# A change to a kernel

A Trainium2 kernel in Tile. Each change is traced through the code before it is run; then its result is given, and at the end why.

## The inputs

From the reference program:

~~~python
kernel_name = 'mk_conv_attn_hybrid_d2_conv_nchw256_b1f00c'
~~~

The reference program's inputs, by name, type and shape:

~~~text
x: float32 [4, 256, 64, 64]
L0_conv_w_in: float32 [256, 256]
L0_conv_w_out: float32 [256, 256]
L0_conv_w_gate: float32 [256, 256]
L0_conv_b_gate: float32 [256]
L0_conv_ln_g: float32 [256]
L0_conv_ln_b: float32 [256]
L0_conv_m_in_w: float32 [1024, 256]
L0_conv_m_conv_w: float32 [512, 4]
L0_conv_m_conv_b: float32 [512]
L0_conv_m_xproj_w: float32 [48, 512]
L0_conv_m_dt_w: float32 [512, 16]
L0_conv_m_dt_b: float32 [512]
L0_conv_m_Alog: float32 [512, 16]
L0_conv_m_D: float32 [512]
L0_conv_m_out_w: float32 [256, 512]
L1_attn_W_in: float32 [1160, 256]
L1_attn_conv_w: float32 [640, 4]
L1_attn_conv_b: float32 [640]
L1_attn_dt_bias: float32 [8]
L1_attn_A_log: float32 [8]
L1_attn_Dp: float32 [8]
L1_attn_gnorm_w: float32 [512]
L1_attn_norm_w: float32 [256]
L1_attn_W_out: float32 [256, 512]
L1_ffn_gate_w: float32 [256, 8]
L1_ffn_gate_b: float32 [8]
L1_ffn_w1: float32 [8, 256, 1024]
L1_ffn_b1: float32 [8, 1024]
L1_ffn_w2: float32 [8, 1024, 256]
L1_ffn_b2: float32 [8, 256]
~~~

## The kernel

This version passes the check below. Parts that the changes do not touch are left out, as marked.

~~~python
from bisect import insort
from contextlib import ExitStack
from heapq import heappop, heappush
import numpy as np
import concourse.bass as bass
import concourse.tile as tile
from concourse import mybir
from concourse.masks import make_identity
from concourse._compat import with_exitstack
F32 = mybir.dt.float32
U32 = mybir.dt.uint32
AF = mybir.ActivationFunctionType
ALU = mybir.AluOpType
AX = mybir.AxisListType
PSUM = bass.MemoryType.PSUM
DRAM = bass.MemoryType.DRAM
P = 128
T = 256
Q = 128
NS = T // Q
C = 256
DI = 512
KC = C // P
KD = DI // P
NST = 16
SQ = 4
R = P // SQ
NG = DI // R
DTR = 16
NH = 8
HD = 64
N2 = 64
TAPS = 4
DTK = 32
NE = 8
FF = 1024
KF = FF // P
FRONT0 = -25
MID0 = -16
TAIL, SSD, BACK = 18, 29, 37
AHEAD = 4
SHIFT = {}
TOK = 4
ROW = TOK + C
class Part:
    def __init__(self, root, steps, like, box):
        self.root, self.steps, self.like, self.box = root, steps, like, box
    @property
    def shape(self):
        return self.like.shape
    def _then(self, step, like, box=None):
        return Part(self.root, self.steps + (step,), like, box or self.box)
    def __getitem__(self, key):
        keys = key if isinstance(key, tuple) else (key,)
        box = None
        if not self.steps:
            box, dim = [], 0
            for k in keys:
                if k is None:
                    continue
                n = self.like.shape[dim]
                dim += 1
                lo, hi, step = k.indices(n) if isinstance(k, slice) else (k, k + 1, 1)
                box.append((lo, hi))
            box = tuple(box)
        return self._then(lambda t: t[key], self.like[key], box)
    def to_broadcast(self, shape):
        return self._then(lambda t: t.to_broadcast(shape), np.broadcast_to(self.like, shape))
    def partition_broadcast(self, n):
        return self._then(lambda t: t.partition_broadcast(n), np.broadcast_to(self.like[None], (n, *self.like.shape)))
    def rearrange(self, how, **sizes):
        return self._then(lambda t: t.rearrange(how, **sizes), self.like)
    def flat(self):
        names = " ".join("abcd"[: len(self.shape) - 1])
        like = np.broadcast_to(self.like.flat[0], (self.shape[0], self.like.size // self.shape[0]))
        return self._then(lambda t: t.rearrange(f"p {names} -> p ({names})"), like)
    def place(self):
        t = self.root.place()
        for step in self.steps:
            t = step(t)
        return t
    def meets(self, box):
        return all(a[0] < b[1] and b[0] < a[1] for a, b in zip(self.box or (), box or ()))
class Root:
    def __init__(self, ring, depth, make, psum):
        self.ring, self.depth, self.make, self.psum = ring, depth, make, psum
        self.tile = self.first = None
        self.seen = []
        self.left = 0
        self.until = 0.0
        self.begun = ring is None
        self.lasting = False
    def place(self):
        if self.tile is None:
            self.tile = self.make()
        return self.tile
class Op:
    def __init__(self, seq, engine, slot, step):
        self.seq, self.engine, self.slot, self.step = seq, engine, slot, step
        self.calls, self.weight, self.lag = [], 0.0, 0.0
        self.port = self.scan = self.ride = self.any_set = False
        self.set = None
        self.behind = self.issued = None
        self.deps, self.users, self.roots = set(), [], []
        self.start = self.end = None
def placed(v):
    return v.place() if isinstance(v, Part) else v
class Plan:
    SIGNAL = {"DVE": 0.13, "ACT": 0.19, "PE": 0.21, "POOL": 0.12}
    BEHIND = {"DVE": .17, "ACT": 0.14, "PE": 0.0, "POOL": 0.13}
    LANES = 8
    SPARE = {}
    PATIENCE = 4.0
    def __init__(self, tc):
        self.tc, self.nc = tc, tc.nc
        self.ops = []
        self.slot(0)
        self.open = None
        self.scans = []
    def tile(self, make, shape, ring, depth, psum=False):
        return Part(Root(ring, depth, make, psum), (), np.broadcast_to(np.float32(0), shape), None)
    def fixed(self, ap):
        p = Part(Root(None, 0, None, False), (), np.broadcast_to(np.float32(0), ap.shape), None)
        p.root.tile = ap
        return p
    def slot(self, n, step=0):
        self.now, self.step = n + step, step
    def note(self, engine, weight, f, args, kw, outs, ins, join=None, lag=0.0, port=False, ride=False):
        op = self.ops[-1] if join is not None and self.open == (join, self.now) else None
        if op is None:
            op = Op(len(self.ops), engine, self.now, self.step)
            self.ops.append(op)
        self.open = (join, self.now) if join is not None else None
        op.calls.append((f, args, kw))
        op.weight += weight
        op.lag = max(op.lag, lag)
        op.port, op.ride = op.port or port, op.ride or ride
        for parts, writes in ((ins, False), (outs, True)):
            for p in parts:
                if not isinstance(p, Part):
                    continue
                root = p.root
                if root not in op.roots:
                    op.roots.append(root)
                    root.left += 1
                    root.first = root.first or op
                for other, wrote, box in root.seen:
                    if other is not op and (writes or wrote) and p.meets(box):
                        op.deps.add(other)
                if writes and p.box is None:
                    root.seen.clear()
                if not root.lasting:
                    root.seen.append((op, writes, p.box))
        return op
    @staticmethod
    def width(p):
        n = 1
        for d in p.shape[1:]:
            n *= d
        return n
    @staticmethod
    def on_sbuf(p):
        return not (isinstance(p, Part) and p.root.psum) and not isinstance(p, (int, float)) and p is not None
    def mm(self, out, left, right, **kw):
        rows, n = out.shape[0], self.width(right)
        w = max(0.224, n / 592) if rows > 64 else max(0.12, n / 1100) if rows > 32 else max(0.15, n / 1500)
        self.note("PE", w, self.nc.tensor.matmul, (out, left, right), kw, (out,), (left, right), join=out.root)
    def transpose(self, out, src, ident):
        w = 0.11 if src.shape[0] > 64 else 0.2
        self.note("PE", w, self.nc.tensor.transpose, (out, src, ident), {}, (out,), (src,), join=out.root)
    def act(self, out, src, func, **kw):
        aps = sum(isinstance(v, Part) or hasattr(v, "ap") for v in kw.values())
        w = 0.06 + self.width(out) / 1130 + 0.09 * aps
        op = self.note("ACT", w, self.nc.scalar.activation, (out, src, func), kw, (out,), (src, *kw.values()))
        op.any_set = func in (AF.Identity, AF.Copy)
    def copy(self, out, src):
        op = self.note("ACT", 0.05 + self.width(out) / 1200, self.nc.scalar.copy, (out, src), {}, (out,), (src,))
        op.any_set = True
    def acts(self, calls):
        ops = []
        for n, f, args, out, src in calls:
            op = self.note("ACT", n, f, args, {}, (out,) if out is not None else (), (src,))
            op.set = ops
            if ops:
                ops[0].deps |= op.deps
                op.deps = {ops[-1]}
            ops.append(op)
        ops[0].deps -= set(ops)
    def dve(self, name, *args, **kw):
        out, *rest = (*args, *kw.values())
        tensors = [a for a in rest if isinstance(a, Part) or hasattr(a, "ap")]
        n = max(self.width(a) for a in (out, *tensors))
        port = len([a for a in tensors if self.on_sbuf(a) and self.width(a) > 1]) > 1
        if name == "tensor_tensor_scan":
            n, port = 2 * n, False
        op = self.note("DVE", (0.06 if n > 4 else 0.1) + n / 960, getattr(self.nc.vector, name), args, kw, (out,), rest, port=port)
        op.scan = name == "tensor_tensor_scan"
        if op.scan:
            self.scans.append(op)
    def tt(self, out, a, b, op):
        self.dve("tensor_tensor", out, a, b, op)
    def gps(self, name, *args, ride=False, **kw):
        w = 0.15 + self.width(args[0]) * 2.1e-3
        f = getattr(self.nc.gpsimd, name)
        self.note("POOL", w, f, args, kw, (args[0],), args[1:], port=True, ride=ride)
    def dma(self, engine, out, src, lag=None, also=None):
        f = (self.nc.scalar if engine == "ACT" else self.nc.sync).dma_start
        if lag is None:
            lag = 3.5 + out.shape[0] * self.width(out) * 4e-6 / 0.37
        return self.note(engine, 0.47, f, (out, src), {}, (out, also), (src,), lag=lag)
    def scatter(self, out, rows, src, bound):
        def f(out, rows, src):
            return self.nc.gpsimd.indirect_dma_start(
                out=out,
                out_offset=bass.IndirectOffsetOnAxis(ap=rows, axis=0),
                in_=src,
                in_offset=None,
                bounds_check=bound,
                oob_is_err=False,
            )
        self.note("POOL", 1.4, f, (out, rows, src), {}, (out,), (rows, src), lag=4.0)
    def order(self):
        engines = ("PE", "DVE", "ACT", "POOL", "SP")
        for op in self.ops:
            op.missing = len(op.deps)
            for d in op.deps:
                d.users.append(op)
            op.ready = 0.0
        waiting = {e: [] for e in engines}
        could = {e: [] for e in engines}
        free = dict.fromkeys(engines, 0.0)
        port = {"DVE": 0.0, "POOL": 0.0}
        rings, queues, events = {}, {}, [0.0]
        for op in sorted(self.ops, key=lambda o: (o.slot, o.seq), reverse=True):
            for root in op.roots:
                if not root.begun and op is root.first:
                    queues.setdefault(root.ring, []).append(root)
        for op in self.ops:
            if not op.missing:
                heappush(waiting[op.engine], (0.0, op.seq, op))
        lanes, landings = ("SP",), []
        done = 0
        scan = before = last = shared = None
        in_set = None
        def room(op, now):
            for root in op.roots:
                if not root.begun:
                    ring, queue = rings.setdefault(root.ring, []), queues[root.ring]
                    ring[:] = [o for o in ring if o.left or o.until > now]
                    while queue[-1].begun:
                        queue.pop()
                    if len(ring) + (queue[-1] is not root) * self.SPARE.get(root.ring, root.depth) >= root.depth:
                        return False
            return True
        while done < len(self.ops):
            if not events:
                left = [o for o in self.ops if o.start is None and not o.missing][:20]
                raise RuntimeError("no order: " + str([(o.engine, o.slot, [r.ring for r in o.roots]) for o in left]))
            now = heappop(events)
            while events and events[0] <= now:
                heappop(events)
            for e in engines:
                while waiting[e] and waiting[e][0][0] <= now:
                    _, _, op = heappop(waiting[e])
                    insort(could[e], (op.slot, op.seq, op))
                if free[e] > now or e in lanes and len(landings) >= self.LANES and landings[-self.LANES] > now:
                    continue
                for i, (_, _, op) in enumerate(could[e]):
                    if e == "ACT" and in_set and not (op.any_set or op.set is in_set):
                        continue
                    if op.ride and not (scan and now - scan.start < 0.2) and now - op.ready < self.PATIENCE:
                        continue
                    if op.port and port["DVE" if e == "POOL" else "POOL"] > now:
                        continue
                    if room(op, now):
                        break
                else:
                    continue
                del could[e][i]
                for root in op.roots:
                    if not root.begun:
                        root.begun = True
                        rings[root.ring].append(root)
                if op.set:
                    in_set = op.set if op is not op.set[-1] else None
                op.start, op.end = now, now + op.weight + op.lag
                free[e] = now + op.weight
                heappush(events, free[e])
                if e in lanes:
                    landings.append(op.end)
                    heappush(events, op.end)
                if op.port:
                    port[e] = free[e]
                if e == "DVE":
                    scan = op if op.scan else None
                    before, last = last, op
                    if op.port:
                        shared = op
                elif op.ride:
                    op.behind = before if scan and now - scan.start < 0.2 else shared
                for root in op.roots:
                    root.left -= 1
                    root.until = max(root.until, op.end + (0.06 if op.lag else self.SIGNAL[e]))
                    if not root.left:
                        heappush(events, root.until)
                for u in op.users:
                    u.missing -= 1
                    late = op.end + (0.06 if op.lag else (self.BEHIND if u.engine == e else self.SIGNAL)[e])
                    u.ready = max(u.ready, late)
                    if u.ride and not u.missing:
                        heappush(events, u.ready + self.PATIENCE)
                    if not u.missing:
                        heappush(waiting[u.engine], (u.ready, u.seq, u))
                        heappush(events, u.ready)
                done += 1
        return sorted(self.ops, key=lambda o: (o.start, o.seq))
    def issue(self):
        for op in self.order():
            for f, args, kw in op.calls:
                op.issued = f(*map(placed, args), **{k: placed(v) for k, v in kw.items()})
            if op.behind is not None:
                self.tc.add_manual_dep(
                    op.issued.ins,
                    op.behind.issued.ins.name,
                    mybir.DependencyInfo(mybir.DependencyClass.Sync, mybir.DependencyReason.DATA),
                    reason="behind what would share the port",
                )
@with_exitstack
def tile_conv_attn_hybrid(ctx: ExitStack, tc: tile.TileContext, a: dict, out: bass.AP, cap: int, st: int):
    nc = tc.nc
    mm = nc.tensor.matmul
    act = nc.scalar.activation
    tt = nc.vector.tensor_tensor
    ts = nc.vector.tensor_scalar
    x = a["x"]
    NB, _, L = x.shape
    NCH = L // T
    NT = NB * L
    NSLOT = NE * cap
    names = iter(range(10**9))
    def nm(s):
        return f"{s}_{next(names)}"
    const = ctx.enter_context(tc.tile_pool(name="const", bufs=1))
    dram1 = ctx.enter_context(tc.tile_pool(name="dram1", bufs=1, space=DRAM))
    tok_d = dram1.tile([NT, C], F32, name="tok_d")
    buf_d = dram1.tile([NSLOT + P, ROW], F32, name="buf_d")
    ident = const.tile([P, P], F32, name="ident")
    make_identity(nc, ident)
    nj = st // P
    units = NT // P + NE - 1
    n_big = (units - NE) // 2
    sizes = (nj, n_big), (1, units - nj * n_big)
    tables = [
        (const.tile([P, n, k], U32, name=f"row_at{k}"), const.tile([P, n], U32, name=f"w_at{k}")) for k, n in sizes
    ]
    def column(value):
        t = const.tile([P, 1], F32, name=nm("col"), tag=nm("col"))
        nc.vector.memset(t, value)
        return t
    one_c = column(1.0)
    eps5_c = column(1e-5)
    EPS = 1.1920928955078125e-07
    epsb_c = column(EPS * 1e-5)
    def mixers(es):
        wp = es.enter_context(tc.tile_pool(name="weights", bufs=1))
        dram2 = es.enter_context(tc.tile_pool(name="dram2", bufs=3, space=DRAM))
        wk = es.enter_context(tc.tile_pool(name="work", bufs=1))
        pw = es.enter_context(tc.tile_pool(name="pw", bufs=1, space=PSUM))
        pu = es.enter_context(tc.tile_pool(name="pu", bufs=1, space=PSUM))
        py_p = es.enter_context(tc.tile_pool(name="py", bufs=1, space=PSUM))
        def load(name, eng=nc.sync):
            src = a[name]
            t = wp.tile(list(src.shape), F32, name=f"w_{name}", tag=f"w_{name}")
            eng.dma_start(t, src)
            return t
        def bank_a():
            return pw.tile([P, 512], F32, name=nm("bank_a"), tag="a", bufs=2)
        w_in = load("w_in")
        w_gate = load("w_gate")
        m_in = load("m_in_w")
        ln_b = load("ln_b")
        m_cw = load("m_conv_w")
# ... lines 383 to 392 left out
        def filled(value, shape, name):
            t = wp.tile(shape, F32, name=name, tag=name)
            nc.gpsimd.memset(t, value)
            return t
        mean_c = filled(1.0 / C, [P, P], "mean_c")
        ones = filled(1.0, [P, P], "ones")
        def mask(name, base, cm, step):
            t = wp.tile([P, P], F32, name=name, tag=name)
            nc.gpsimd.affine_select(
                out=t, in_=ones, pattern=[[step, P]], compare_op=ALU.is_ge, fill=0.0, base=base, channel_multiplier=cm
            )
            return t
        upto = mask("upto", 0, -1, 1)
        after = mask("after", -1, 1, -1)
        def diagonal(scales, name):
            rows, n = scales.shape
            t = wp.tile([rows, n, rows], F32, name=name, tag=name)
            for i in range(n):
                nc.gpsimd.tensor_scalar(t[:, i], ident[:rows, :rows], scales[:, i : i + 1], None, ALU.mult)
            return t
        sum4 = wp.tile([P, R], F32, name="sum4", tag="sum4")
# ... lines 414 to 418 left out
        w_nat = wk.tile([P, KC, C], F32, name="w_nat", tag="sq", bufs=1)
        for m in range(KC):
            for k in range(KC):
                nc.tensor.transpose(
                    pt_s[:, (m * KC + k) * P : (m * KC + k + 1) * P], w_in[:, k, m * P : (m + 1) * P], ident
                )
        nc.scalar.copy(w_nat, pt_s.rearrange("p (m l) -> p m l", m=KC))
        pt_s = bank_a()
        for k in range(KC):
            for m in range(KC):
# ... lines 429 to 434 left out
                )
        nc.scalar.copy(w_gate, pt_s.rearrange("p (k g) -> p k g", k=KC))
        w_cen = wp.tile([P, KC, C], F32, name="w_cen", tag="w_cen")
        w_mean = wp.tile([P, KC], F32, name="w_mean", tag="w_mean")
# ... lines 439 to 448 left out
        m_inb = wp.tile([P, 2 * KD], F32, name="m_inb", tag="m_inb")
        pt_s = bank_a()
        for o in range(2 * KD):
            for k in range(KC):
                mm(pt_s[:, o : o + 1], m_in[:, k, o * P : (o + 1) * P], ln_b[:, k : k + 1], start=k == 0, stop=k == KC - 1)
        nc.scalar.copy(m_inb, pt_s[:, : 2 * KD])
        for k in range(KC):
            ts(m_in[:, k], m_in[:, k], ln_g[:, k : k + 1], None, ALU.mult)
        act(neg_a0, neg_a0, AF.Exp)
        ts(neg_a0, neg_a0, -1.0, None, ALU.mult)
        py = py_p.tile([P, 512], F32, name="py0", tag="py", bufs=1)
        mm(py, ident, m_in[:, 0, :512], start=True, stop=True)
        rank = wp.tile([P, NE], F32, name="rank", tag="rank")
        nc.gpsimd.iota(rank, pattern=[[-1, NE]], base=NE, channel_multiplier=0, allow_small_or_imprecise_dtypes=True)
        base_slot = wp.tile([P, NE], F32, name="base_slot", tag="base_slot")
# ... lines 464 to 466 left out
        n_slots = wp.tile([P, NS], F32, name="n_slots", tag="n_slots")
        nc.gpsimd.memset(n_slots, float(NSLOT))
        number = wp.tile([P, NS], F32, name="number", tag="number")
# ... lines 470 to 472 left out
        SETS = "natural_log_exp_and_others"
        nc.scalar.preload_act_table_set(SETS)
        r = Plan(tc)
        def work(shape, tag, bufs=1):
            return r.tile(lambda: wk.tile(shape, F32, name=nm(tag), tag=tag, bufs=bufs), shape, tag, bufs)
        def bank(pool, tag, bufs):
            def get(*shape):
                make = lambda: pool.tile([P, *shape], F32, name=nm(tag), tag=tag, bufs=bufs)
                return r.tile(make, [P, *shape], tag, bufs, psum=True)
            return get
        bank_a, bank_b, bank_c = bank(pw, "a", 2), bank(pw, "b", 1), bank(pw, "c", 2)
        bank_u = bank(pu, "ub", 1)
        bank_y = bank(py_p, "py", 1)
        def scratch(shape, tag):
            return r.tile(lambda: dram2.tile(shape, F32, name=nm(tag), tag=tag), shape, tag, 3)
        def later(n, name, shape=None):
            r.slot(n)
            src = a[name]
            t = r.fixed(wp.tile(list(shape or src.shape), F32, name=f"w_{name}", tag=f"w_{name}"))
            r.dma("SP", t if shape is None else t[:, :, : src.shape[-1]], src)
            return t
        def later_diagonal(n, scales, name):
            k = scales.shape[1]
            t = r.fixed(wp.tile([P, k, P], F32, name=name, tag=name))
            for i in range(k):
                r.slot(n + 0.2 * i)
                r.gps("tensor_scalar", t[:, i], ident, scales[:, i : i + 1], None, ALU.mult)
            return t
        s_in = later(-22, "W_in", [P, KC, 2 * DI + 2 * N2 + NH + NE])
        s_nw = later(-22, "norm_w")
        s_out = later(-18, "W_out", [P, KD, C + NE])
        s_gn = later(-18, "gnorm_w")
        g_w = later(-18, "gate_w")
        s_cw = later(-17, "conv_w")
        s_cwbc = later(-17, "conv_w_bc")
        s_d = later(-17, "Dp")
        s_cb, s_cbbc, s_dtb, neg_a1, g_b = (
            later(-16, n) for n in ("conv_b", "conv_b_bc", "dt_bias", "A_log", "gate_b")
        )
        taps_x = r.fixed(wp.tile([P, NG, R], F32, name="taps_x", tag="taps_x"))
# ... lines 513 to 527 left out
        for k in range(KC):
            r.tt(g_w[:, k], g_w[:, k], pt_s, ALU.subtract)
        r.copy(s_in[:, :, -NE:], g_w)
        for k in range(KD):
            pt_s = bank_c(KC, P)
            for m in range(KC):
                r.transpose(pt_s[:, m], s_out[:, k, m * P : (m + 1) * P], ident)
            turned = work([P, KC, P], "sq")
            r.copy(turned, pt_s)
            pt_s = bank_c(NE)
            for m in range(KC):
                r.mm(pt_s, turned[:, m], g_w[:, m], start=m == 0, stop=m == KC - 1)
            r.copy(s_out[:, k, C:], pt_s)
        for t in (s_in, s_out, s_cb, s_cbbc, s_dtb, neg_a1, g_b, taps_x, diag_bc, diag_d1):
            t.root.lasting = True
        routed = r.fixed(buf_d)
        def load_x(k_, tag):
            xin = work([P, KC, T], tag)
            r.dma("SP", xin, x[k_.b].rearrange("(k p) l -> p k l", p=P)[:, :, k_.c * T : (k_.c + 1) * T])
            return xin
        def half_tanh(t):
            return nc.scalar.activation(t, t, AF.Tanh, scale=0.5)
        def silus(*tiles, gates=0):
            def weight(t):
                return 0.06 + Plan.width(t) / 1130
            load = 1.3
            calls = [(weight(t), nc.scalar.activation, (t, t, AF.Silu), t, t) for t in tiles]
            calls += [(weight(t[:, :KC]), half_tanh, (t[:, :KC],), t[:, :KC], t[:, :KC]) for t in tiles[:gates]]
            calls[0] = (calls[0][0] + load, *calls[0][1:])
            calls.append((load, nc.scalar.preload_act_table_set, (SETS,), None, None))
            r.acts(calls)
        def inv_sqrt(dst, src, eps, scale=1.0):
            r.act(dst, src, AF.Ln, bias=eps, scale=scale)
            r.act(dst, dst, AF.Exp, scale=-0.5)
        def over_channels(t):
            return t[:, None, :].to_broadcast([P, KC, T])
        def halo(raw, tag, first):
            if first:
                r.gps("memset", raw[:, :, : TAPS - 1], 0.0)
            else:
                r.gps("tensor_copy", raw[:, :, : TAPS - 1], carry[tag])
        def keep(raw, tag):
            tail = work([raw.shape[0], raw.shape[1], TAPS - 1], f"tail_{tag}", 2)
            r.gps("tensor_copy", tail, raw[:, :, T:])
            carry[tag] = tail
        def spread_rows(d):
            return d.rearrange("(j g) c l -> (g c) j l", j=KD)
        def to_taps(raw, tag):
            d = scratch([NG, R, TAPS - 1 + T], tag)
            r.dma("SP", spread_rows(d), raw)
            return d
        def tapped(d, j):
            t = work([P, SQ, T], "raw4", 2)
            for k in range(TAPS):
                r.dma(
                    "SP",
                    t[k * R : (k + 1) * R],
                    d[j * SQ : (j + 1) * SQ, :, k : k + T].rearrange("g c l -> c g l"),
                )
            return t
        def convolve_taps(raw4, weights, j, dst, bias, get):
            pi = get(T)
            for i in range(SQ):
                r.mm(pi[i * R : (i + 1) * R], weights[:, j * SQ + i], raw4[:, i], start=True, stop=True)
            r.act(dst, pi, AF.Identity, bias=bias[:, j : j + 1])
        def convolve(raw, weights, j, dst, bias, get):
            pi = get(T)
            for k in range(TAPS):
                r.mm(pi, weights[:, j * TAPS + k], raw[:, j, k : k + T], start=k == 0, stop=k == TAPS - 1)
            r.act(dst, pi, AF.Identity, bias=bias[:, j : j + 1])
        carry = {}
        class Chunk:
            def __init__(self, i, b, c):
                self.i, self.b, self.c, self.nth = i, b, c, -1
            def at(self, n):
                self.nth += 1
                r.slot(self.i * NST, n + SHIFT.get(self.nth, 0.0))
        def front0(k_):
            first = k_.c == 0
# ... lines 607 to 697 left out
        for i in range(3):
            t = wp.tile([P, SQ, T], F32, name=f"da{i}", tag=f"da{i}")
            nc.gpsimd.memset(t[:, :, 0:1], 0.0)
            da_bufs.append(t)
        turn = iter(range(10**9))
        def decay_tile():
            return r.tile(lambda: da_bufs[next(turn) % len(da_bufs)], [P, SQ, T], "da", len(da_bufs))
        def scan(k_):
            later = k_.c > 0
            k_.hlast = work([P, NG, SQ], "hlast", 2)
            bc4 = []
            for f in range(SQ):
                k_.at(f - AHEAD)
                t = work([P, 2, T], "bc4", SQ + 2)
                for q in range(SQ):
                    r.dma("SP", t[q * R : (q + 1) * R], k_.bc_d[:, f * SQ + q].partition_broadcast(R))
                bc4.append(t)
                if later:
                    if f == 0:
                        b0 = work([P, SQ], "b0", 2)
                    r.copy(b0[:, f : f + 1], t[:, 0, :1])
            for j in range(KD):
                both = []
                for name, src in (("dt4", k_.dt_d), ("u4", k_.u_d)):
                    k_.at(j * SQ - AHEAD)
                    t = work([P, SQ, T], name, 2)
                    for q in range(SQ):
                        r.dma(
                            "SP", t[q * R : (q + 1) * R], src[j * SQ : (j + 1) * SQ].rearrange("g c l -> c g l")
                        )
                    both.append(t)
                dt4, u4 = both
                if j % 2 == 0:
                    both = []
                    for s, name, n in ((1, "pass", -AHEAD), (0, "gate", 3)):
                        k_.at(j * SQ + n)
                        t = work([P, 2, T], name)
                        r.dma("SP", t, k_.gx_d[s * KD + j : s * KD + j + 2].rearrange("j p l -> p j l"))
                        both.append(t)
                    passed, gate = both
                sl = slice(j * SQ, (j + 1) * SQ)
                k_.at(j * SQ - 1)
                if later:
                    e0 = work([P, SQ, SQ], "e0", 2)
                    r.gps("tensor_tensor", e0, neg_a0[:, sl], dt4[:, :, 0:1].to_broadcast([P, SQ, SQ]), ALU.mult)
                    r.act(e0, e0, AF.Exp)
                    r.gps("tensor_tensor", e0, e0, k_.prev.hlast[:, sl], ALU.mult)
                    u0 = work([P, SQ, SQ], "u0", 2)
                    r.gps(
                        "tensor_tensor",
                        u0,
                        b0[:, None].to_broadcast([P, SQ, SQ]),
                        u4[:, :, 0:1].to_broadcast([P, SQ, SQ]),
                        ALU.mult,
                    )
                    r.gps("tensor_tensor", e0, e0, u0, ALU.add)
                for f in range(SQ):
                    u = j * SQ + f
                    bc = bc4[f]
                    k_.at(u - 1)
                    da = decay_tile()
                    for q in range(SQ):
                        r.act(da[:, q, 1:], dt4[:, q, 1:], AF.Exp, scale=neg_a0[:, j * SQ + q, f : f + 1])
                    k_.at(u)
                    ub = bank_u(SQ, T)
                    t0 = 0
                    if later:
                        t0 = 1
                        r.copy(ub[:, :, 0], e0[:, :, f])
                    r.tt(ub[:, :, t0:], u4[:, :, t0:], bc[:, 0, None, t0:].to_broadcast([P, SQ, T - t0]), ALU.mult)
                    h = work([P, SQ, T], "h", 3)
                    r.dve("tensor_tensor_scan", h.flat(), da.flat(), ub.flat(), 0.0, ALU.mult, ALU.add)
                    k_.at(u + 1)
                    r.copy(k_.hlast[:, sl, f], h[:, :, T - 1])
                    p = work([P, SQ, T], "p", 2)
                    r.gps("tensor_tensor", p, h, bc[:, 1, None, :].to_broadcast([P, SQ, T]), ALU.mult, ride=True)
                    k_.at(u + 2)
                    if f == 0:
                        if j % 2 == 0:
                            py = bank_y(2, T)
                            for i in range(2):
                                r.act(py[:, i], passed[:, i], AF.Copy, scale=m_d[:, j + i : j + i + 1])
                    for i in range(SQ):
                        r.mm(
                            py[i * R : (i + 1) * R, j % 2],
                            sum4,
                            p[:, i],
                            start=False,
                            stop=j % 2 == 1 and f == SQ - 1 and i == SQ - 1,
                            skip_group_check=True,
                        )
                    r.open = None
                if j == 0:
                    k_.g = work([P, KD, T], "g0")
                if j % 2 == 1:
                    r.tt(k_.g[:, j - 1 : j + 1], gate, py, ALU.mult)
        def tail0(k_):
            k_.at(TAIL - AHEAD)
            xin = load_x(k_, "xtail")
            z = work([P, KC, T], "z")
            r.dma("SP", z, k_.z_d.rearrange("k p l -> p k l"))
            k_.at(TAIL)
            po = bank_b(KC, T)
            for m in range(KC):
                for k in range(KD):
                    r.mm(po[:, m], m_out[:, k, m * P : (m + 1) * P], k_.g[:, k], start=k == 0, stop=k == KD - 1)
            r.dve("scalar_tensor_tensor", z, z, 1.0, po, ALU.add, ALU.mult)
            k_.at(TAIL + 1)
            k_.x1 = x1 = bank_b(NS, C)
            for s in range(NS):
                toks = slice(s * Q, (s + 1) * Q)
                for k in range(KC):
                    r.mm(x1[:, s], xin[:, k, toks], w_res[:, k], start=k == 0, stop=False)
                for k in range(KC):
                    r.mm(x1[:, s], z[:, k, toks], w_out[:, k], start=False, stop=k == KC - 1)
        def front1(k_):
            first = k_.c == 0
            x1 = k_.x1
            stats = work([P, NS, nc.vector.BN_STATS_DIM], "stats", 2)
            mv = work([P, NS, nc.vector.BN_AGGR_DIM], "mv", 2)
            for s in range(NS):
                r.dve("bn_stats", out=stats[:, s], in_=x1[:, s])
                r.dve("bn_aggr", out=mv[:, s], in_=stats[:, s])
            k_.at(TAIL + 2)
            logs = work([P, 2, NS], "logs", 2)
            scale = work([P, 2, NS], "scale", 2)
            shift = work([P, 2, NS], "shift", 2)
            ratio = work([P, NS], "ratio", 2)
            r.act(logs[:, 0], mv[:, :, 1], AF.Ln, bias=epsb_c, scale=1.0 + EPS)
            r.act(logs[:, 1], mv[:, :, 1], AF.Ln, bias=eps5_c)
            r.act(scale, logs, AF.Exp, scale=-0.5)
            r.dve(
                "scalar_tensor_tensor",
                shift,
                mv[:, None, :, 0].to_broadcast([P, 2, NS]),
                -1.0,
                scale,
# ... lines 835 to 850 left out
            xn = work([P, KC, T], "xn")
            r.copy(xn, pt)
            r.tt(ratio, ratio, scale[:, 1], ALU.mult)
            raw = work([P, KD, TAPS - 1 + T], "raw")
# ... lines 855 to 858 left out
            for mp in range(2):
                pi = bank_b(2, T)
                for m in range(2):
                    o = DI + (mp * 2 + m) * P
                    for k in range(KC):
                        r.mm(pi[:, m], s_in[:, k, o : o + P], xn[:, k], start=k == 0, stop=k == KC - 1)
                r.copy(raw[:, mp * 2 : mp * 2 + 2, TAPS - 1 :], pi)
            keep(raw, "raw1")
            d = to_taps(raw, "raw1_d")
# ... lines 868 to 870 left out
            for k in range(KC):
                r.mm(pi, s_in[:, k, o : o + P], xn[:, k], start=k == 0, stop=k == KC - 1)
            r.copy(rbc[:, 0, TAPS - 1 :], pi)
            keep(rbc, "rbc")
            o = 2 * DI + 2 * N2
# ... lines 876 to 881 left out
            v = work([P, NS, NH], "dv", 2)
            r.tt(v, pd[:, :, :NH], s_dtb[:, None].to_broadcast([P, NS, NH]), ALU.add)
            r.tt(res[:, :, C:], pd[:, :, NH:], ratio[:, :, None].to_broadcast([P, NS, NE]), ALU.mult)
            k_.pre1 = pre1 = work([P, 2 * KD, T], "pre1")
            for mp in range(2):
                k_.at(TAIL + 6 + mp)
                pi = bank_b(2, T)
                for m in range(2):
                    o = (mp * 2 + m) * P
                    for k in range(KC):
                        r.mm(pi[:, m], s_in[:, k, o : o + P], xn[:, k], start=k == 0, stop=k == KC - 1)
                r.copy(pre1[:, mp * 2 : mp * 2 + 2], pi)
            k_.at(TAIL + 6)
            e = work([P, NS, NH], "de", 2)
# ... lines 896 to 910 left out
            k_.da1 = da = work([P, NS, NH], "da1", 2)
            r.tt(da, dt, neg_a1[:, None].to_broadcast([P, NS, NH]), ALU.mult)
            for j in range(KD):
                k_.at(TAIL + 6 + j)
# ... lines 915 to 919 left out
        def ssd(k_):
# ... lines 921 to 938 left out
            for s in range(NS):
# ... lines 940 to 961 left out
                r.tt(gm, pg, upto, ALU.mult)
                r.tt(decay, decay, gm[:, None].to_broadcast([P, NH, Q]), ALU.mult)
                r.tt(cdec, cdec, cc[:, None, sl].to_broadcast([P, hh, Q]), ALU.mult)
                px = bank_c(NH, HD)
                for j in range(KD):
                    r.transpose(px[:, 2 * j : 2 * j + 2].flat(), xs[:, j, sl], ident)
                xdt = work([P, NH, HD], "xdt")
                r.tt(xdt, px, dt[:, s, :, None].to_broadcast([P, NH, HD]), ALU.mult)
                pb = bank_c(N2)
                r.transpose(pb, bcs[:N2, sl], ident[:N2, :N2])
                bt = work([P, N2], "bt", 2)
                r.copy(bt, pb)
                k_.at(SSD + 3 + 3 * s)
                state = carry["state"]
                po = bank_c(KD, Q)
                def half(h):
                    return po[h % 2 * HD : (h % 2 + 1) * HD, h // 2]
# ... lines 979 to 982 left out
                for h in range(NH):
                    hs, q = halves[h % 2], h // 2
                    r.mm(half(h), state[hs, q], cdec[hs, q], start=False, stop=h == NH - 1, skip_group_check=True)
                r.tt(xdt, xdt, dend[:, :, None].to_broadcast([P, NH, HD]), ALU.mult)
                r.tt(sz[:, :, sl], sz[:, :, sl], po, ALU.mult)
                ph = bank_c(hh, HD)
                for g, hs in enumerate(halves):
                    r.mm(ph[hs], bt, xdt[:, g::2], start=True, stop=True)
                new = work([P, hh, HD], "state", 2)
                r.tt(new, state, hend[:, :, None].to_broadcast([P, hh, HD]), ALU.mult)
                r.tt(new, new, ph, ALU.add)
                carry["state"] = new
# ... lines 995 to 997 left out
        def back1(k_):
# ... lines 999 to 1029 left out
            def small(tag):
                return work([P, NS, NE], tag, 2)
            def per(t):
                return t[:, :, None].to_broadcast([P, NS, NE])
            def along(t):
                return t[:, None].to_broadcast([P, NS, NE])
            ex = small("ex")
            r.tt(ex, pl, rstd.to_broadcast([P, NS, NE]), ALU.mult)
            r.tt(ex, ex, along(g_b), ALU.add)
            red = work([P, 5, NS], "red", 2)
# ... lines 1040 to 1069 left out
            dest = r.tile(
                lambda: wk.tile([P, NS], U32, name=nm("dest"), tag="dest", bufs=2), [P, NS], "dest", 2
# ... lines 1072 to 1084 left out
        for i in range(NSLOT // P // 5):
            r.slot(i)
            dst = buf_d[i * P * 5 : (i + 1) * P * 5, :].rearrange("(p k) w -> p k w", p=P)
            clear.append(r.dma("SP", dst, blank[:, :1, :ROW].to_broadcast([P, 5, ROW]), also=routed))
        clear.append(r.dma("SP", buf_d[NSLOT:], blank[:, 0, :ROW], also=routed))
        lag = 2
        for i in range(len(chunks) + lag):
# ... lines 1092 to 1096 left out
            if one:
                one.at(MID0)
                todo.append(one.pre0)
            if two:
                two.at(SSD - 1)
# ... lines 1102 to 1122 left out
        def line(i, *shape):
            n = int(np.prod(shape))
            part = room[i][:, used[i] : used[i] + n]
            used[i] += n
            return part.rearrange("p (a b) -> p a b", b=shape[1]) if len(shape) > 1 else part
        def iota(t, step, n, cm=0):
            r.gps("iota", t, [[step, n]], 0, cm, allow_small_or_imprecise_dtypes=True)
            return t
        def over(t, n, inner):
            return t[:, :, None].to_broadcast([P, *n]) if inner else t[:, None].to_broadcast([P, *n])
        per = cap // P
        which_e, place = iota(line(0, NE), 1, NE), iota(line(0, nj), P, nj, 1)
        counts, one, zero_e, n_units, pairs, ends, starts, taken, rest, gone = (line(0, NE) for _ in range(10))
        r.gps("memset", one, 1.0)
        r.gps("memset", zero_e, 0.0)
        r.copy(counts, total)
        for sums, first, step, n in ((n_units, 0, P, per), (pairs, P, 2 * P, per // 2)):
            steps, some = line(0, n), line(0, NE, n)
# ... lines 1141 to 1143 left out
        def upto_here(ends, starts, n):
            r.dve("tensor_tensor_scan", ends, one, n, 0.0, ALU.mult, ALU.add)
            r.tt(starts, ends, n, ALU.subtract)
        upto_here(ends, starts, pairs)
        r.dve("tensor_scalar", taken, starts, -1.0, float(n_big), ALU.mult, ALU.add)
        r.dve("scalar_tensor_tensor", taken, taken, 0.0, pairs, ALU.max, ALU.min)
        r.dve("scalar_tensor_tensor", rest, taken, -2.0, n_units, ALU.mult, ALU.add)
        r.dve("tensor_scalar", gone, taken, float(st), None, ALU.mult)
        for (k, nblk), (rows_at, ws_at), n_blocks, behind in zip(sizes, tables, (taken, rest), (zero_e, gone)):
            rows_at, ws_at = r.fixed(rows_at), r.fixed(ws_at)
            upto_here(ends, starts, n_blocks)
# ... lines 1155 to 1175 left out
            r.dve("tensor_scalar", which, which, float(NE - 1), float(P), ALU.min, ALU.mult)
            r.tt(ws_at, which, place[:, :1].to_broadcast([P, nblk]), ALU.add)
        r.issue()
    def experts(es):
        wp = es.enter_context(tc.tile_pool(name="expert_w", bufs=3))
        wk = es.enter_context(tc.tile_pool(name="expert_work", bufs=2))
        pt_p = es.enter_context(tc.tile_pool(name="pt", bufs=2, space=PSUM))
        ph_p = es.enter_context(tc.tile_pool(name="ph", bufs=4, space=PSUM))
        po_p = es.enter_context(tc.tile_pool(name="po", bufs=2, space=PSUM))
        zero = wk.tile([P, C], F32, name="zero", tag="zero", bufs=1)
        nc.vector.memset(zero, 0.0)
        def gather(out, src, rows, n):
            nc.gpsimd.indirect_dma_start(
                out=out,
                out_offset=None,
                in_=src,
                in_offset=bass.IndirectOffsetOnAxis(ap=rows, axis=0),
                bounds_check=n - 1,
                oob_is_err=False,
            )
        W1, W2 = KC * FF, KF * C
        def begin(nj, i):
            w = wp.tile([P, W1 + W2 + KF + C], F32, name=nm("w"), tag="w")
            row_at, w_at = tables[nj == 1]
            st = nj * P
            rows = wk.tile([P, 2, ROW], F32, name=nm("rows"), tag="rows", bufs=4)[:, :nj]
# ... lines 1202 to 1204 left out
            tn = wk.tile([P, 2, C], F32, name=nm("tn"), tag="tn")
            for j in range(nj):
                act(tn[:, j], rows[:, j, TOK:], AF.Identity, scale=rows[:, j, 1:2], bias=rows[:, j, 2:3])
            number = wk.tile([P, 2], U32, name=nm("number"), tag="number", bufs=4)[:, :nj]
            nc.vector.tensor_copy(number, rows[:, :, 3])
            xt = wk.tile([P, KC, 2 * P], F32, name=nm("xt"), tag="xt")[:, :, :st]
            pt = pt_p.tile([P, KC, 2 * P], F32, name=nm("pt"), tag="pt")[:, :, :st]
# ... lines 1212 to 1218 left out
        for at, (_, nj, _) in enumerate(line_up):
# ... lines 1220 to 1225 left out
            hid = wk.tile([P, KF, 2 * P], F32, name=nm("hid"), tag="hid")[:, :, :st]
            for f in range(KF):
                if f == KF // 2 and at + 1 < len(line_up):
                    now = begin(*line_up[at + 1][1:])
                ph = ph_p.tile([P, 2 * P], F32, name=nm("ph"), tag="ph")[:, :st]
# ... lines 1231 to 1236 left out
            y = wk.tile([P, 2, C], F32, name=nm("y"), tag="y")[:, :nj]
            fixed = wk.tile([P, 2, C], F32, name=nm("fixed"), tag="fixed")[:, :nj]
            ok = wk.tile([P, 2, C], U32, name=nm("ok"), tag="ok", bufs=1)[:, :nj]
            po = po_p.tile([P, 2, C], F32, name=nm("po"), tag="po")[:, :nj]
            for j in range(nj):
                for f in range(KF):
                    mm(po[:, j], hid[:, f, j * P : (j + 1) * P], w2[:, f], start=f == 0, stop=f == KF - 1)
            tt(y, po, b2[:, None].to_broadcast([P, nj, C]), ALU.add)
            for j in range(nj):
                act(y[:, j], y[:, j], AF.Copy, scale=rows[:, j, 0:1])
# ... lines 1247 to 1249 left out
            tt(ok, y, y, ALU.not_equal)
            nc.vector.copy_predicated(fixed, ok, zero[:, None].to_broadcast([P, nj, C]))
            tt(fixed, fixed, rows[:, :, TOK:], ALU.add)
            for j in range(nj):
# ... lines 1254 to 1261 left out
    def turn(es):
        wk = es.enter_context(tc.tile_pool(name="out_work", bufs=4))
        pt_p = es.enter_context(tc.tile_pool(name="out_ps", bufs=6, space=PSUM))
        W = 1024
        nj = W // P
        half = nj // 2
        for b in range(NB):
            for c in range(L // W):
                i = b * L + c * W
                rows = wk.tile([P, nj, C], F32, name=nm("outrows"), tag="outrows")
                nc.sync.dma_start(rows, tok_d[i : i + W].rearrange("(p j) d -> p j d", p=P))
                o = wk.tile([P, KC, W], F32, name=nm("o"), tag="o")
                for k in range(KC):
                    for h in range(2):
                        pt = pt_p.tile([P, half, P], F32, name=nm("pto"), tag="pto")
# ... lines 1277 to 1281 left out
                        else:
                            nc.scalar.copy(to, pt)
                nc.scalar.dma_start(out[b].rearrange("(k p) l -> p k l", p=P)[:, :, c * W : (c + 1) * W], o)
    for phase in (mixers, experts, turn):
        with ExitStack() as es:
            if phase is mixers:
                es.enter_context(tc.manual_schedule())
            phase(es)
def layouts(i):
    def blocks(w):
        w = np.asarray(w)
        return w.reshape(-1, P, w.shape[1]).transpose(1, 0, 2)
    def cols(v):
        return np.asarray(v).reshape(-1, P).T
    def wide(w):
        pad = np.zeros((w.shape[0], DTK - DTR), w.dtype)
        return np.concatenate([w[:, :DTR], pad, w[:, DTR:]], axis=1)
    def by_tap(w):
        return np.asarray(w).reshape(KD, P, TAPS).transpose(1, 0, 2).reshape(P, KD * TAPS)
    def by_row(w):
        return np.asarray(w).reshape(NG, R, TAPS).transpose(2, 1, 0).reshape(P, NG)
    def spread(v):
        return np.broadcast_to(np.asarray(v), (P, len(v)))
# ... lines 1305 to 1349 left out
def kernel(**inputs):
# ... lines 1351 to 1358 left out
    for name, v in given.items():
        arrays[f"in_{name}_dram"] = v
        args[name] = nc.dram_tensor(
            f"in_{name}_dram", v.shape, mybir.dt.from_np(v.dtype), kind="ExternalInput"
        ).ap()
    out = nc.dram_tensor("out_dram", (nb, C, hh * ww), F32, kind="ExternalOutput").ap()
# ... lines 1365 to 1369 left out
~~~

## The check

Each version is built for the chip and then run in the instruction-level simulator with its race detector on. The run must end, and the outputs must be finite and agree with the reference within bounds. A version can fail by a data race, a semaphore race, a deadlock, NaN or inf, wrong values, a read of memory that it has not written, or a refusal by the build. The simulator fills memory that was never written with NaN and refuses most reads of bytes that still belong to an earlier tile. Tile gives a tile its slot at its first write; tiles of one tag take their slots in the order in which the code first writes them, while other ready work may be reordered; a deadlock over slots is found when the kernel is built.

## Change 1, to the kernel above

~~~diff
--- before.py
+++ after.py
@@ -117,6 +117,7 @@
         self.slot(0)
         self.open = None
         self.scans = []
+        self.apart = []
     def tile(self, make, shape, ring, depth, psum=False):
         return Part(Root(ring, depth, make, psum), (), np.broadcast_to(np.float32(0), shape), None)
     def fixed(self, ap):
@@ -176,6 +177,7 @@
     def copy(self, out, src):
         op = self.note("ACT", 0.05 + self.width(out) / 1200, self.nc.scalar.copy, (out, src), {}, (out,), (src,))
         op.any_set = True
+        return op
     def acts(self, calls):
         ops = []
         for n, f, args, out, src in calls:
@@ -197,8 +199,9 @@
         op.scan = name == "tensor_tensor_scan"
         if op.scan:
             self.scans.append(op)
+        return op
     def tt(self, out, a, b, op):
-        self.dve("tensor_tensor", out, a, b, op)
+        return self.dve("tensor_tensor", out, a, b, op)
     def gps(self, name, *args, ride=False, **kw):
         w = 0.15 + self.width(args[0]) * 2.1e-3
         f = getattr(self.nc.gpsimd, name)
@@ -315,9 +318,16 @@
                 done += 1
         return sorted(self.ops, key=lambda o: (o.start, o.seq))
     def issue(self):
+        apart = {}
+        for pair in self.apart:
+            for a, b in (pair, pair[::-1]):
+                apart[a] = b
         for op in self.order():
             for f, args, kw in op.calls:
                 op.issued = f(*map(placed, args), **{k: placed(v) for k, v in kw.items()})
+            other = apart.get(op)
+            if other is not None and other.issued is not None:
+                self.tc.declare_no_dep(op.issued.ins, other.issued.ins, reason="no element in common")
             if op.behind is not None:
                 self.tc.add_manual_dep(
                     op.issued.ins,
@@ -763,8 +773,10 @@
                     t0 = 0
                     if later:
                         t0 = 1
-                        r.copy(ub[:, :, 0], e0[:, :, f])
-                    r.tt(ub[:, :, t0:], u4[:, :, t0:], bc[:, 0, None, t0:].to_broadcast([P, SQ, T - t0]), ALU.mult)
+                        head = r.copy(ub[:, :, 0], e0[:, :, f])
+                    rest = r.tt(ub[:, :, t0:], u4[:, :, t0:], bc[:, 0, None, t0:].to_broadcast([P, SQ, T - t0]), ALU.mult)
+                    if later:
+                        r.apart.append((head, rest))
                     h = work([P, SQ, T], "h", 3)
                     r.dve("tensor_tensor_scan", h.flat(), da.flat(), ub.flat(), 0.0, ALU.mult, ALU.add)
                     k_.at(u + 1)
~~~

### Trace

1. The diff, hunk by hunk.
 - Hunk 1 adds the list `self.apart`.
 - Hunk 2 makes `copy` return its `Op`.
 - Hunk 3 makes `dve` and `tt` return theirs.
 - Hunk 4, in `issue`, maps each op of a pair to its partner. When the second of the pair is issued, it calls `self.tc.declare_no_dep(op.issued.ins, other.issued.ins, ...)`.
 - Hunk 5, in `scan`, names the ACT copy into `ub[:, :, 0]` `head` and the DVE multiply into `ub[:, :, t0:]` `rest`. It appends the pair when `later` holds. The buffer is the PSUM tile of tag `ub`, `bufs=1`. No shape, tag or index changes.

2. Python side of the new returns. `note` returns `op` on every path. `copy` and `dve` both call it without `join`, so each makes a fresh `Op` with one call, and `op.issued` is that single instruction. `Op` defines no `__eq__`, so it hashes by identity and works as a dict key. Existing callers of `r.copy` and `r.tt` ignore the result. `head` is assigned only under `if later`, and it is read only under the second `if later`. These hunks close.

3. The pairing loop. `for a, b in (pair, pair[::-1])` sets `apart[head] = rest` and `apart[rest] = head`. At the first op issued, `other.issued` is `None` from `Op.__init__`, so nothing happens. At the second, both are set and the declaration is made once. It is therefore made whichever op the planner starts first. The implementation of `declare_no_dep` is not printed. By name and argument it removes the dependency between these two instructions, leaving dependencies on other instructions in place.

4. When the pair exists. `later = k_.c > 0`. `turn` reads `L // W` with `W = 1024`, so an image with any output there has at least 4 chunks of `T = 256`. Chunk c=0 makes no pair. Chunks c=1, 2, 3 and on make one for each of j=0..3, f=0..3, which is 16 pairs per chunk. First pair u=0, a middle one u=7, last u=15.

5. Place of `ub`. `bank_u(SQ, T)` makes `[128, 4, 256]` F32, which is 4096 bytes per partition: two PSUM banks. Rows q=0,1 lie in the first bank and q=2,3 in the second. `head` writes element 0 of each row: words 0 and 256 of each bank. `rest` writes words 1..255 and 257..511 of each bank. Both cover all 128 partitions, so all four quadrants. No element is common, but both banks and every quadrant are.

6. Does disjointness in elements suffice? The Trainium skill's PSUM page says it does not. Two different engines on one bank and 32-partition quadrant at once raise `PSUM_COLLISION`, including ScalarE against VectorE, and including disjoint columns. A colliding ScalarE or VectorE write is mostly dropped. The guard has to be by bank and quadrant, so the reason text "no element in common" does not answer the hazard.

7. Was any order between the two already in the planner? In `note`, an edge is added only if `p.meets(box)`. The box of `head` is ((0,128),(0,4),(0,1)) and that of `rest` is ((0,128),(0,4),(1,256)). In the third dimension `a[0] < b[1] and b[0] < a[1]` asks 0<256 and 1<1, which is false. So `deps` has no edge, and the plan's start times do not turn into waits in any case. Only the bank-level dependency of Tile between the two instructions kept them apart, and this is the one declared away.

8. Could another chain still order `head` before `rest`? `rest` reads `u4` and `bc`, both filled by SP DMAs. Its slot needs the previous `ub` tile to be finished, whose last reader is the previous scan on DVE itself. That previous scan waited for ACT ops such as its own `head` and its `da` exponentials, all for u-1. Nothing it waits on is `head` of u, because `head` of u writes the slot that this very scan still reads.

9. The other direction: could `rest` be ordered before `head`? `head` reads `e0`, made by POOL and ACT once per j before f=0, from `dt4`, `k_.prev.hlast`, `b0` and `u4`. None of those depends on `rest` of u. Its slot wait is on the previous scan. The scan of u does need both, but it comes after them and orders neither against the other.

10. Run by hand at u=7 (j=1, f=3). Scan 6 ends and frees the one `ub` slot. DVE can go on to `rest` of 7, whose free size is 4·255 = 1020 elements, about 1.1 µs by the plan's `n / 960`. ACT, once it sees scan 6 complete, can start `head` of 7, since `e0` was ready well before. By the plan's figure `SIGNAL["DVE"]` is 0.13 µs, which falls inside the 1.1 µs of `rest`. Both engines then write both banks together. At u=0 and u=15 the same two conditions hold; u=0 may be delayed by `e0`, but no wait is added.

11. Reads after the pair: is the scan still safe? `ub.flat()` has box ((0,128),(0,4),(0,256)) carried from the root or `None`; with `p.box` None, `meets` uses `zip` over an empty tuple and `all` gives True, so planner edges to both writers exist. Tile too tracks the scan against each writer, and neither dependency is declared away. The scan's input closes as ordered.

12. Legality. `rest` takes two SBUF inputs and writes F32 to PSUM on VectorE; `head` is F32 on ScalarE. Both are allowed and unchanged. No space grows: banks are a 2, b 1, c 2, ub 2, py 1, total 8 as before. No new wait appears, so no new cycle arises for a deadlock.

13. Weighing. The certain finding is that ACT and DVE writes to the same two banks in all quadrants have no order left for every chunk with c>0. The planner never held that edge, and both engines are released by the same scan. Lost writes would come after that, as a consequence. The remaining doubt is whether `declare_no_dep` keeps the bank edge, or whether the detector judges by element alone. The forecast is a race report on the PSUM banks of `ub`.

Verdict before the run: it fails with a data race (chance of passing: 22 in 100).

### Result

The version failed with a data race.

~~~text
PsumBankConflict: PSUM bank conflict (core 0): Activation WRITE(ub_213_1143) and the earlier DVE WRITE(ub_213_1143) both use PSUM bank 5, partitions 0-31, and nothing orders them: the earlier instruction is DVE instruction #77 and engine Activation is only synchronized with DVE instructions through #75.
Prior Instruction I-1148 : DVE TensorTensor wait:S[DVE_49]>=75 out=[dt.float32@ub_213_1143_set+1:[[1024, 128], [256, 4], [1, 255]]] in=[dt.float32@u4_166_930_set+1:[[1024, 128], [256, 4], [1, 255]], dt.float32@bc4_123_740_set+1:[[512, 128], [0, 4], [1, 255]]] op=AluOpType.mult  update:S[DVE_49]++1
Current Instruction I-1144 : ACT TensorCopy out=[dt.float32@ub_213_1143_set:[[1024, 128], [256, 4]]] in=[dt.float32@e0_163_918_set+1:[[16, 128], [4, 4]]]  update:S[Activation_49]+=2
~~~

## Why change 1 failed

Another version passed the same check. Against the failing version:

~~~diff
--- before.py
+++ after.py
@@ -117,7 +117,6 @@
         self.slot(0)
         self.open = None
         self.scans = []
-        self.apart = []
     def tile(self, make, shape, ring, depth, psum=False):
         return Part(Root(ring, depth, make, psum), (), np.broadcast_to(np.float32(0), shape), None)
     def fixed(self, ap):
@@ -177,7 +176,6 @@
     def copy(self, out, src):
         op = self.note("ACT", 0.05 + self.width(out) / 1200, self.nc.scalar.copy, (out, src), {}, (out,), (src,))
         op.any_set = True
-        return op
     def acts(self, calls):
         ops = []
         for n, f, args, out, src in calls:
@@ -199,9 +197,8 @@
         op.scan = name == "tensor_tensor_scan"
         if op.scan:
             self.scans.append(op)
-        return op
     def tt(self, out, a, b, op):
-        return self.dve("tensor_tensor", out, a, b, op)
+        self.dve("tensor_tensor", out, a, b, op)
     def gps(self, name, *args, ride=False, **kw):
         w = 0.15 + self.width(args[0]) * 2.1e-3
         f = getattr(self.nc.gpsimd, name)
@@ -318,16 +315,9 @@
                 done += 1
         return sorted(self.ops, key=lambda o: (o.start, o.seq))
     def issue(self):
-        apart = {}
-        for pair in self.apart:
-            for a, b in (pair, pair[::-1]):
-                apart[a] = b
         for op in self.order():
             for f, args, kw in op.calls:
                 op.issued = f(*map(placed, args), **{k: placed(v) for k, v in kw.items()})
-            other = apart.get(op)
-            if other is not None and other.issued is not None:
-                self.tc.declare_no_dep(op.issued.ins, other.issued.ins, reason="no element in common")
             if op.behind is not None:
                 self.tc.add_manual_dep(
                     op.issued.ins,
@@ -773,10 +763,8 @@
                     t0 = 0
                     if later:
                         t0 = 1
-                        head = r.copy(ub[:, :, 0], e0[:, :, f])
-                    rest = r.tt(ub[:, :, t0:], u4[:, :, t0:], bc[:, 0, None, t0:].to_broadcast([P, SQ, T - t0]), ALU.mult)
-                    if later:
-                        r.apart.append((head, rest))
+                        r.dve("tensor_copy", ub[:, :, 0], e0[:, :, f])
+                    r.tt(ub[:, :, t0:], u4[:, :, t0:], bc[:, 0, None, t0:].to_broadcast([P, SQ, T - t0]), ALU.mult)
                     h = work([P, SQ, T], "h", 3)
                     r.dve("tensor_tensor_scan", h.flat(), da.flat(), ub.flat(), 0.0, ALU.mult, ALU.add)
                     k_.at(u + 1)
~~~

The cause is the pair put into `r.apart` in `scan`: `head = r.copy(ub[:, :, 0], e0[:, :, f])` on ACT and `rest = r.tt(ub[:, :, t0:], ...)` on DVE. `issue` then calls `self.tc.declare_no_dep(...)` on them with the reason "no element in common".

The elements are indeed disjoint. Still, `ub` is [128, 4, 256] F32, 4096 bytes per partition or two banks, and both instructions write both banks on all partitions.

The message names the pair. I-1148, the DVE TensorTensor, waits for `S[DVE_49]>=75` and is DVE #77. I-1144, the ACT copy, is synchronized with DVE only through #75, so nothing orders it against #77. Both use bank 5, partitions 0-31. Number 75 is likely the release by the previous scan.

The deciding rule is in the message and in the Trainium skill's PSUM page: two engines must be kept apart by bank and quadrant, not by address.

In the original kernel the same two writes stand, ordered by Tile's same-bank dependency. The repair removes the declaration and issues `r.dve("tensor_copy", ub[:, :, 0], e0[:, :, f])`, so both writes sit in one in-order engine queue. That is a cure.

A chip would be harmed if the writes overlap: the skill page has ScalarE and VectorE writes to one bank and quadrant raise `PSUM_COLLISION`, with writes mostly dropped. This version was not run on a chip.

The trace in hindsight. The forecast was right. Step 6 decided it, with steps 7 to 9 showing that no other chain orders the pair.

Step 7 is false in "do not turn into waits in any case": for an op with `behind` set, `issue` adds a Sync dependency through `add_manual_dep`. Only `ride` ops on POOL get one, so `head` and `rest` gain none.

The other counts hold on recount: 4096 bytes, 16 pairs per later chunk, 1020 elements, 8 banks.

Steps 3 and 13 rested on a guess about the unprinted `declare_no_dep`. The result settles that it removes the bank edge and that the detector judges by bank. Step 13's "every chunk with c>0" is shown for one pair only. No second fault was named.

To carry over. When a change declares two PSUM writes from different engines independent, compare their banks and 32-partition quadrants rather than their elements, then look for any other wait that orders them.
